# Expert phase: releasing the gathered-row buffers early through a small copy of each tile's gate weights and destination rows, and fetching tiles one step further ahead

A Trainium2 kernel in raw Bass, reviewed for correctness before it was run.

## The reference

~~~python
import numpy as np
import jax
import jax.numpy as jnp
def _softmax(x, axis=-1):
    return jax.nn.softmax(x, axis=axis)
def _gelu(x):
    return jax.nn.gelu(x, approximate=True)
def _silu(x):
    return jax.nn.silu(x)
def _sigmoid(x):
    return jax.nn.sigmoid(x)
def _layernorm(x, axis=-1, eps=1e-05):
    m = jnp.mean(x, axis=axis, keepdims=True)
    v = jnp.var(x, axis=axis, keepdims=True)
    return (x - m) / jnp.sqrt(v + eps)
def _scatter_add(tgt, idx, src, axis=0):
    return tgt.at[idx].add(src)
def _segment_sum(src, seg, n):
    return jax.ops.segment_sum(src, seg, n)
kernel_name = 'mk_decoder_postln_d1_seqx_r4_9f4146'
def setup_inputs(seed: int=0):
    np.random.seed(seed)
    _w = jnp.asarray
    def _rec_inputs():
        import jax
        import jax.numpy as jnp
        _rk = jax.random.key(seed)
        x = 7.22e-05 + 1 * jax.random.normal(jax.random.fold_in(_rk, 1), (8, 512, 256), jnp.float32)
        _lenS = 512 - jax.random.randint(jax.random.fold_in(_rk, 7), (8,), 0, max(1, 512 // 4) + 1, jnp.int32)
        _lenS2 = 512 - jax.random.randint(jax.random.fold_in(_rk, 8), (8,), 0, max(1, 512 // 4) + 1, jnp.int32)
        _ctx_1024P = jax.random.normal(jax.random.fold_in(_rk, 11), (8, 16, 256), jnp.float32)
        _ctx_1024c = jax.random.dirichlet(jax.random.fold_in(_rk, 511), 0.3 * jnp.ones((16,), jnp.float32), (8, 512))
        _ctx_1024t = jnp.einsum('bsk,bkd->bsd', _ctx_1024c, _ctx_1024P)
        _ctx_1024t = _ctx_1024t * jax.lax.rsqrt(jnp.mean(jnp.square(_ctx_1024t)) + 1e-12) * 0.953939
        ctx_1024 = 4.13588e-05 + 0.999923 * (_ctx_1024t + 0.3 * jax.random.normal(jax.random.fold_in(_rk, 611), (8, 512, 256), jnp.float32))
        fside_BxSxS2_0 = -1.47943e-05 + 1.00017 * jax.random.normal(jax.random.fold_in(_rk, 12), (8, 512, 512), jnp.float32)
        return (x, ctx_1024, fside_BxSxS2_0)
    x, ctx_1024, fside_BxSxS2_0 = _rec_inputs()
    def _L0_attn_setup():
        import jax, jax.numpy as jnp
        import numpy as np
        LN_EPS = 1e-05
        NUM_HEAD = 16
        key = jax.random.key(seed)
        ks = jax.random.split(key, 10)
        B, S, E = (2, 512, 256)
        sc = 0.02
        return {'x': jax.random.normal(ks[0], (B, S, E), jnp.float32), 'wq': jax.random.normal(ks[1], (E, E), jnp.float32) * sc, 'bq': jax.random.normal(ks[2], (E,), jnp.float32) * sc, 'wk': jax.random.normal(ks[3], (E, E), jnp.float32) * sc, 'bk': jax.random.normal(ks[4], (E,), jnp.float32) * sc, 'wv': jax.random.normal(ks[5], (E, E), jnp.float32) * sc, 'bv': jax.random.normal(ks[6], (E,), jnp.float32) * sc, 'wo': jax.random.normal(ks[7], (E, E), jnp.float32) * sc, 'bo': jax.random.normal(ks[8], (E,), jnp.float32) * sc, 'gamma': jnp.ones((E,), jnp.float32), 'beta': jnp.zeros((E,), jnp.float32)}
    _L0_attn_all = _L0_attn_setup()
    _L0_attn_in = {k: v for k, v in _L0_attn_all.items() if k in ('wq', 'bq', 'wk', 'bk', 'wv', 'bv', 'wo', 'bo', 'gamma', 'beta')}
    del _L0_attn_all
    def _L0_xattn_setup():
        import jax, jax.numpy as jnp
        import numpy as np
        D = 256
        key = jax.random.key(seed)
        ks = jax.random.split(key, 13)
        B, S, d = (4, 512, D)
        inp = {'q_in': jax.random.normal(ks[0], (B, S, d), jnp.float32), 'k_in': jax.random.normal(ks[1], (B, S, d), jnp.float32), 'v_in': jax.random.normal(ks[2], (B, S, d), jnp.float32), 'phi_risk': jax.random.normal(ks[3], (B, S, S), jnp.float32), 'phi_prio': jax.random.normal(ks[4], (B, S, S), jnp.float32), 'phi_impl': jax.random.normal(ks[5], (B, S, S), jnp.float32), 'Wq': jax.random.normal(ks[6], (d, d), jnp.float32) / np.sqrt(d), 'bq': jax.random.normal(ks[7], (d,), jnp.float32) * 0.01, 'Wk': jax.random.normal(ks[8], (d, d), jnp.float32) / np.sqrt(d), 'bk': jax.random.normal(ks[9], (d,), jnp.float32) * 0.01, 'Wv': jax.random.normal(ks[10], (d, d), jnp.float32) / np.sqrt(d), 'bv': jax.random.normal(ks[11], (d,), jnp.float32) * 0.01, 'beta_risk': jnp.float32(0.1), 'beta_prio': jnp.float32(0.1), 'beta_impl': jnp.float32(0.1)}
        return inp
    _L0_xattn_all = _L0_xattn_setup()
    _L0_xattn_in = {k: v for k, v in _L0_xattn_all.items() if k in ('Wq', 'bq', 'Wk', 'bk', 'Wv', 'bv', 'beta_risk', 'beta_prio', 'beta_impl')}
    del _L0_xattn_all
    def _L0_ffn_setup():
        import jax, jax.numpy as jnp
        import numpy as np
        TOP_K = 2
        key = jax.random.key(seed)
        ks = jax.random.split(key, 6)
        B, T, H, E, F = (2, 512, 256, 8, 1024)
        s = 0.02
        return {'hidden_states': jax.random.normal(ks[0], (B, T, H), dtype=jnp.float32), 'router_w': jax.random.normal(ks[1], (E, H), dtype=jnp.float32) * s, 'w1': jax.random.normal(ks[2], (E, F, H), dtype=jnp.float32) * s, 'b1': jax.random.normal(ks[3], (E, F), dtype=jnp.float32) * s, 'w2': jax.random.normal(ks[4], (E, H, F), dtype=jnp.float32) * s, 'b2': jax.random.normal(ks[5], (E, H), dtype=jnp.float32) * s}
    _L0_ffn_all = _L0_ffn_setup()
    _L0_ffn_in = {k: v for k, v in _L0_ffn_all.items() if k in ('router_w', 'w1', 'b1', 'w2', 'b2')}
    del _L0_ffn_all
    return {'x': x, 'ctx_1024': ctx_1024, 'fside_BxSxS2_0': fside_BxSxS2_0, 'L0_attn_wq': _L0_attn_in['wq'], 'L0_attn_bq': _L0_attn_in['bq'], 'L0_attn_wk': _L0_attn_in['wk'], 'L0_attn_bk': _L0_attn_in['bk'], 'L0_attn_wv': _L0_attn_in['wv'], 'L0_attn_bv': _L0_attn_in['bv'], 'L0_attn_wo': _L0_attn_in['wo'], 'L0_attn_bo': _L0_attn_in['bo'], 'L0_attn_gamma': _L0_attn_in['gamma'], 'L0_attn_beta': _L0_attn_in['beta'], 'L0_xattn_Wq': _L0_xattn_in['Wq'], 'L0_xattn_bq': _L0_xattn_in['bq'], 'L0_xattn_Wk': _L0_xattn_in['Wk'], 'L0_xattn_bk': _L0_xattn_in['bk'], 'L0_xattn_Wv': _L0_xattn_in['Wv'], 'L0_xattn_bv': _L0_xattn_in['bv'], 'L0_xattn_beta_risk': _L0_xattn_in['beta_risk'], 'L0_xattn_beta_prio': _L0_xattn_in['beta_prio'], 'L0_xattn_beta_impl': _L0_xattn_in['beta_impl'], 'L0_ffn_router_w': _L0_ffn_in['router_w'], 'L0_ffn_w1': _L0_ffn_in['w1'], 'L0_ffn_b1': _L0_ffn_in['b1'], 'L0_ffn_w2': _L0_ffn_in['w2'], 'L0_ffn_b2': _L0_ffn_in['b2']}
def reference(x, ctx_1024, fside_BxSxS2_0, L0_attn_wq, L0_attn_bq, L0_attn_wk, L0_attn_bk, L0_attn_wv, L0_attn_bv, L0_attn_wo, L0_attn_bo, L0_attn_gamma, L0_attn_beta, L0_xattn_Wq, L0_xattn_bq, L0_xattn_Wk, L0_xattn_bk, L0_xattn_Wv, L0_xattn_bv, L0_xattn_beta_risk, L0_xattn_beta_prio, L0_xattn_beta_impl, L0_ffn_router_w, L0_ffn_w1, L0_ffn_b1, L0_ffn_w2, L0_ffn_b2):
    import jax
    import jax.numpy as jnp
    def _L0_attn_ref(x, wq, bq, wk, bk, wv, bv, wo, bo, gamma, beta):
        import jax, jax.numpy as jnp
        import numpy as np
        LN_EPS = 1e-05
        NUM_HEAD = 16
        B, S, E = x.shape
        H = NUM_HEAD
        D = E // H
        Q = x @ wq + bq
        K = x @ wk + bk
        V = x @ wv + bv
        Q = Q.reshape(B * H, S, D)
        K = K.reshape(B * H, S, D)
        V = V.reshape(B * H, S, D)
        scores = jnp.einsum('bqd,bkd->bqk', Q, K) / jnp.sqrt(jnp.float32(D))
        attn = jax.nn.softmax(scores, axis=-1)
        ctx = jnp.einsum('bqk,bkd->bqd', attn, V)
        ctx = ctx.reshape(B, S, E)
        out = ctx @ wo + bo
        out = out + x
        mu = jnp.mean(out, axis=-1, keepdims=True)
        var = jnp.var(out, axis=-1, keepdims=True)
        out = (out - mu) * jax.lax.rsqrt(var + LN_EPS) * gamma + beta
        return out
    def _L0_xattn_ref(q_in, k_in, v_in, phi_risk, phi_prio, phi_impl, Wq, bq, Wk, bk, Wv, bv, beta_risk, beta_prio, beta_impl):
        import jax, jax.numpy as jnp
        import numpy as np
        D = 256
        d = q_in.shape[-1]
        scale = jnp.asarray(d, q_in.dtype) ** (-0.5)
        Q = q_in @ Wq.T + bq
        K = k_in @ Wk.T + bk
        V = v_in @ Wv.T + bv
        att = jnp.einsum('bsd,btd->bst', Q, K) * scale
        att = att + beta_risk * phi_risk + beta_prio * phi_prio - beta_impl * phi_impl
        w = jax.nn.softmax(att, axis=-1)
        return jnp.einsum('bst,btd->bsd', w, V)
    def _L0_ffn_ref(hidden_states, router_w, w1, b1, w2, b2):
        import jax, jax.numpy as jnp
        import numpy as np
        TOP_K = 2
        x = hidden_states
        router_logits = jnp.einsum('bth,eh->bte', x, router_w)
        topk_values, topk_indices = jax.lax.top_k(router_logits, TOP_K)
        topk_weights = jax.nn.softmax(topk_values.astype(jnp.float32), axis=-1).astype(x.dtype)
        h1 = jnp.einsum('bth,efh->btef', x, w1) + b1
        h1 = jax.nn.gelu(h1, approximate=False)
        expert_outputs = jnp.einsum('btef,ehf->bteh', h1, w2) + b2
        gather_idx = topk_indices[..., None]
        topk_expert_outputs = jnp.take_along_axis(expert_outputs, gather_idx, axis=2)
        mixed_output = jnp.sum(topk_expert_outputs * topk_weights[..., None], axis=2)
        return mixed_output
    x = _layernorm(x + _L0_attn_ref(x, L0_attn_wq, L0_attn_bq, L0_attn_wk, L0_attn_bk, L0_attn_wv, L0_attn_bv, L0_attn_wo, L0_attn_bo, L0_attn_gamma, L0_attn_beta), axis=-1)
    x = _layernorm(x + _L0_xattn_ref(x, ctx_1024, ctx_1024, fside_BxSxS2_0, fside_BxSxS2_0, fside_BxSxS2_0, L0_xattn_Wq, L0_xattn_bq, L0_xattn_Wk, L0_xattn_bk, L0_xattn_Wv, L0_xattn_bv, L0_xattn_beta_risk, L0_xattn_beta_prio, L0_xattn_beta_impl), axis=-1)
    x = _layernorm(x + _L0_ffn_ref(x, L0_ffn_router_w, L0_ffn_w1, L0_ffn_b1, L0_ffn_w2, L0_ffn_b2), axis=-1)
    return x
_drawn_inputs = setup_inputs
def setup_inputs(seed=0):
    import zlib
    import numpy as np
    out = dict(_drawn_inputs(seed))
    spreads = {'L0_attn_gamma': (1.0, 0.2), 'L0_attn_beta': (0.0, 0.1)}
    factors = {'fside_BxSxS2_0': 7.779,
     'L0_attn_wq': 8.0,
     'L0_attn_bq': 8.0,
     'L0_attn_wk': 8.0,
     'L0_attn_bk': 8.0,
     'L0_attn_wv': 8.0,
     'L0_attn_bv': 8.0,
     'L0_attn_wo': 8.0,
     'L0_attn_bo': 18.269,
     'L0_xattn_bq': 27.168,
     'L0_xattn_bk': 64.0,
     'L0_xattn_bv': 5.149,
     'L0_ffn_b1': 8.0,
     'L0_ffn_b2': 3.862}
    for name, (base, spread) in spreads.items():
        noise = np.random.default_rng([zlib.crc32(name.encode()), seed]).standard_normal(out[name].shape)
        drawn = base * np.exp(spread * noise) if base else spread * noise
        out[name] = jnp.asarray(drawn.astype(out[name].dtype))
    for name, factor in factors.items():
        out[name] = (out[name] * factor).astype(out[name].dtype)
    return out
~~~

## The kernel before

This version passed the check below.

Parts that the change does not touch are left out, as marked.

~~~python
from contextlib import ExitStack
import concourse.bass as bass
from concourse import mybir
F32 = mybir.dt.float32
BF16 = mybir.dt.bfloat16
FP16 = mybir.dt.float16
I32 = mybir.dt.int32
U32 = mybir.dt.uint32
ALU = mybir.AluOpType
ACT = mybir.ActivationFunctionType
AX = mybir.AxisListType
P = 128
E = 256
ET = E // P
HEADS = 4
HT = 32
G = 16
D = 16
S = 512
NJ = S // P
B = 8
T = B * S
UNITS = T // P
QB = S // P
TERMS = 6
KROWS = TERMS * D
VW = 50
NE = 8
FF = 1024
FC = FF // P
REGION = T + P
XW = E + 2
TILES = (2 * T + NE * (P - 1)) // P
DUMP = T
LAST = 4
GROUPS = UNITS // LAST
EPS = 1e-5
# ... lines 38 to 47 left out
def at(count):
    if not isinstance(count, Count):
        return count
    return count.add if isinstance(count.base, int) else count.base * count.mul + count.add
class Unit:
    def __init__(self, base, off, total=UNITS):
        self.base, self.off, self.total = base, off, total
        self.r = off % 4
        self.n = Count(base, 4, off)
        self.b = Count(base, 1, off // 4)
    def plus(self, k):
        return Unit(self.base, self.off + k, self.total)
    def fixed(self):
        return isinstance(self.base, int)
    def real(self):
        return not self.fixed() or 0 <= self.off < self.total
    def among_first(self, k):
        return self.fixed() and self.off < k
    def first(self):
        return self.fixed() and self.off == 0
def build_decoder(nc, a, out):
    ctx = ExitStack()
    with ctx:
        def sb(name, shape, dt):
            return ctx.enter_context(nc.sbuf_tensor("b_" + name, shape, dt))
        def ps(name, shape, dt):
            return ctx.enter_context(nc.psum_tensor("p_" + name, shape, dt))
        def sem(name):
            return ctx.enter_context(nc.semaphore("s_" + name))
        sorted_x = nc.dram_tensor("sorted_x", (NE * REGION + P, XW), F32).ap()
        sums = nc.dram_tensor("sums", (T + P, E), F32).ap()
# ... lines 79 to 145 left out
        x1t = sb("x1t", [P, ET, P], F32)
        qxt = sb("qxt", [P, ET, P], F32)
        kx = sb("kx", [P, 2 * ET * S], F32)
        vx = sb("vx", [P, 2 * QB * E], F32)
        nmx5 = sb("nmx5", [P, 2], F32)
        sum5 = sb("sum5", [P, 2], F32)
        y2 = sb("y2", [P, E], F32)
        pl = sb("pl", [P, 2, 2, XW], F32)
        x2t = sb("x2t", [P, ET, P], F32)
        lg = sb("lg", [P, NE], F32)
        top = sb("top", [P, 8], F32)
        topi = sb("topi", [P, 8], U32)
        topf = sb("topf", [P, 2], F32)
        oh = sb("oh", [P, 2, NE], F32)
        chosen = sb("chosen", [P, NE], BF16)
        gate = sb("gate", [P, 3], F32)
        base = sb("base", [P, NE], F32)
        ohb = sb("ohb", [P, 2, NE], F32)
        slotf = sb("slotf", [P, 2], F32)
        slot = sb("slot", [P, 2, 2], U32)
        cnt = sb("cnt", [P, NE], F32)
        w1 = arena1
        b1 = sb("b1", [P, NE * FC], F32)
        b2 = phi[:, :, :].rearrange("p u s -> p (u s)")
        pad = sb("pad", [P, XW], F32)
        iotap = sb("iotap", [P, 2], F32)
        starts = sb("starts", [P, NE], F32)
        padf = sb("padf", [P, NE], F32)
        padto = sb("padto", [P, NE], U32)
        cnt_i = sb("cnt_i", [1, 2, NE], I32)
        plan = sb("plan", [1, 4, NE], F32)
        tiles = sb("tiles", [1, TILES], F32)
        past = kx[0:1, 0:TILES * NE].rearrange("p (t e) -> p t e", e=NE)
        jump = kx[0:1, TILES * NE:2 * TILES * NE].rearrange("p (t e) -> p t e", e=NE)
        tabf = sb("tabf", [1, 3, TILES], F32)
        table = sb("table", [1, 2, TILES], I32)
        xg = sb("xg", [P, 4, XW], F32)
        w1f = arenaf[:, :].rearrange("p (a f) -> p a f", a=2)
        xgt = x1t, x2t
        hidden = [kx[:, 0:FC * P], kx[:, FC * P:2 * FC * P]]
        bw = sb("bw", [P, E], F32)
        yo = vx[:, 0:2 * E].rearrange("p (a e) -> p a e", a=2)
        tot = arena1[:, 0:UNITS * E].rearrange("p (u e) -> p u e", e=E)
        fout = arena1[:, UNITS * E:2 * UNITS * E].rearrange("p (u e) -> p u e", e=E)
        fst = sb("fst", [P, 2, LAST, 6], F32)
        fmv = sb("fmv", [P, 2, LAST, 2], F32)
        fve = sb("fve", [P, 2, LAST], F32)
        frs = sb("frs", [P, 2, LAST], F32)
        fnb = sb("fnb", [P, 2, LAST], F32)
        pm = ps("pm", [P, 2, S], F32)
        pe_ = ps("pe", [P, 2, S], F32)
        pv = ps("pv", [P, 2, S], F32)
        pz = ps("pz", [P, 2, S], F32)
        def zb(bank):
            return pz[:, bank, :].bitcast(BF16)
        VEND = 2 * NJ * VW
        mrow_t = pv[:, 0, VEND:VEND + P // 2].bitcast(BF16)
        scores8 = pv[:, 1, VEND:VEND + NE]
        prefix = pv[:, 1, VEND + NE:VEND + 2 * NE]
        totals = pv[:, 1, VEND + 2 * NE:VEND + 3 * NE]
        s_wf = sem("first_weights_loaded")
        s_w = sem("weights_loaded")
        s_k = sem("constants_made")
        s_c2 = sem("coef_made")
        s_xt = [sem(f"xt_loaded{g}") for g in range(4)]
        s_xp = [sem(f"x_phi_loaded{g}") for g in range(4)]
        s_pqk = sem("proj_qk_done")
        s_pvv = sem("proj_v_done")
        s_q32 = sem("q32_written")
        s_h = sem("high_parts")
        s_r = sem("first_rest")
        s_m = sem("middle_parts")
        s_xv = sem("value_parts")
        s_rep = sem("parts_replicated")
        s_tr = sem("stack_transposed")
# ... lines 221 to 245 left out
        s_x1te = sem("x1t_written")
        s_qt = sem("qx_done")
        s_qte = sem("qx_written")
        s_kt = sem("kx_done")
        s_kte = sem("kx_written")
        s_vt = sem("vx_done")
        s_vte = sem("vx_written")
        s_ph = sem("phi_scaled")
        s_s = sem("cross_scores")
        s_t = sem("cross_max")
        s_e5 = sem("cross_exp")
        s_pt = sem("cross_p_transposed")
        s_pte = sem("cross_pt_written")
        s_pv5 = sem("cross_values")
        s_l5 = sem("ln5_steps")
        s_rs5 = sem("rstd5")
        s_x2 = sem("x2_written")
        s_pl2 = sem("x2_second_copy")
        s_x2d = [sem(f"x2_stored{g}") for g in range(2)]
        s_x2t = sem("x2_transposed")
        s_x2te = sem("x2t_written")
        s_rt = sem("router_done")
        s_rc = sem("choice_steps")
        s_e2 = sem("gate_exp")
        s_pf = sem("prefix_done")
        s_rd = sem("slot_steps")
        s_sc = [sem(f"rows_scattered{g}") for g in range(2)]
        s_w1 = sem("w1_loaded")
        s_w2 = sem("w2_loaded")
        s_b = sem("expert_biases_loaded")
        s_pad = sem("pad_steps")
        s_padd = sem("pads_written")
        s_plan = sem("plan_steps")
        s_tab = sem("table_written")
        s_fx = [sem(f"tile_loaded{g}") for g in range(4)]
        s_ft = sem("tile_transposed")
        s_fxt = sem("tile_t_written")
        s_fw = sem("w1_fetched")
        s_fh = sem("hidden_banks")
        s_fg = sem("gelu_banks")
        s_fy = sem("expert_out")
        s_fb = sem("bias_weighted")
        s_fo = sem("result_written")
        s_fs = sem("results_scattered")
        s_rl = [sem(f"sums_loaded{g}") for g in range(GROUPS)]
        s_ln = sem("last_ln_steps")
        s_nb = sem("last_bias")
        s_lr = sem("last_rstd")
        s_ly = sem("first_half_normalised")
        s_la = sem("second_half_normalised")
        s_out = sem("output_stored")
        block = ctx.enter_context(nc.Block())
        first_loads = [(wqkv[:], a["wqkv"]), (bqkv[:], a["bqkv"].partition_broadcast(P))]
        loads = [
            (wo[:], a["wo"]), (wqx[:], a["wqx"]), (wkx[:], a["wkx"]), (wvx[:], a["wvx"]),
            (rw[:], a["rw"]), (bo[:], a["bo"].partition_broadcast(P)),
            (gamma[:], a["gamma"].partition_broadcast(P)), (beta[:], a["beta"].partition_broadcast(P)),
            (bvx[:], a["bvx"].partition_broadcast(P)), (bqx[:], a["bqx"]), (bkx[:], a["bkx"]),
            (betas[:, 0:1], a["beta_risk"].partition_broadcast(P)),
            (betas[:, 1:2], a["beta_prio"].partition_broadcast(P)),
            (betas[:, 2:3], a["beta_impl"].partition_broadcast(P)),
        ]
        NLOADS = 16 * len(loads)
        NCONST = 16
        STACKS = [8, 11, 12, 13]
        LEADS = dict(front=3, peak=2, row=1, soft=0, attn=-1, cross=-2, route=-3)
        def stages(i):
            return {name: Unit(i.base[name] if i.looped else 0, i.off + lead) for name, lead in LEADS.items()}
        def shared(u):
            return u.fixed() and UNITS - 2 <= u.off < UNITS
        class Iteration:
            def __init__(self, base, off):
                self.base, self.off, self.looped = base, off, base is not None
        def own(eng, b, most=6):
            copy = eng.alloc_register(f"stage_base{nc.next_id()}")
            eng.reg_mov(copy, b)
            return eng.snap(copy, min_val=1, max_val=most)
        def run(eng, iteration):
# ... lines 324 to 329 left out
            for n in range(28, 35):
                iteration(stages(Iteration(None, n)), n == 28)
        def run_tiles(eng, iteration):
            for n in range(-1, 4):
                iteration(Unit(0, n, TILES))
            with eng.Fori(1, (TILES - 2) // 4) as b:
                base = own(eng, b, (TILES - 2) // 4 - 1)
                for r in range(4):
                    iteration(Unit(base, r, TILES))
            for n in range(4 * ((TILES - 2) // 4), TILES + 1):
                iteration(Unit(0, n, TILES))
        @block.sync
        def _(sp):
            def load_t(u):
                if not u.real():
                    return
                if not (u.among_first(4)):
                    sp.wait_ge(s_vt, at(u.n - 3))
                sp.dma_start(xt[:, u.r], a["xt"][bass.ds(at(u.n), 1)].rearrange("o p e t -> p (o e) t")).then_inc(s_xt[u.r], 16)
                sp.dma_start(ct[:, u.r], a["ct"][bass.ds(at(u.n), 1)].rearrange("o p e t -> p (o e) t")).then_inc(s_xt[u.r], 16)
            with nc.allow_non_contiguous_dma(reason="bias columns"):
                for dst, src in first_loads:
                    sp.dma_start(dst, src).then_inc(s_wf, 16)
                load_t(Unit(0, 0))
                for dst, src in loads:
                    sp.dma_start(dst, src).then_inc(s_w, 16)
            def iteration(st_, _):
                load_t(st_["front"].plus(1))
                i = st_["soft"]
                if i.real():
                    if not (i.among_first(4)):
                        sp.wait_ge(s_ph, at(i.n - 3))
                    sp.dma_start(xin[:, i.r], a["x"][bass.ds(at(i.n), 1)].rearrange("o t e -> (o t) e")).then_inc(s_xp[i.r], 16)
                    sp.dma_start(phi[:, i.r], a["phi"][bass.ds(at(i.n), 1)].rearrange("o t e -> (o t) e")).then_inc(s_xp[i.r], 16)
                u = st_["route"]
                if u.real():
                    sp.wait_ge(s_x2, at(u.n + 1))
                    sp.dma_start(sums[bass.ds(at(u.n) * P, P), :], pl[:, u.r % 2, 0, 0:E]).then_inc(s_x2d[u.r % 2], 16)
                u = st_["row"]
                if u.real():
# ... lines 370 to 374 left out
                if u.real():
                    sp.wait_ge(s_xv, at(u.n + 1))
                    sp.nop(nofuse=True)
                    if not (u.among_first(4)):
                        sp.wait_ge(s_pv, at(4 * u.n - 12))
                    for hh in range(HEADS):
# ... lines 381 to 390 left out
                iteration(st_, entry)
                soft = st_["soft"]
                if not soft.fixed():
                    return
                if soft.off == UNITS - 3:
                    sp.wait_ge(s_vt, UNITS)
                    sp.wait_ge(s_tr, 4 * UNITS)
                    for g in range(4):
                        sp.wait_ge(s_vs[g], 256 * UNITS // 4)
                    load_w1(0, 1, 2, 3)
                if soft.off == UNITS - 2:
                    sp.wait_ge(s_mxq, 16 * UNITS)
                    sp.wait_ge(s_qkt, 16 * (UNITS - 2))
                    load_w1(4)
                    load_w2(6)
                if soft.off == UNITS - 1:
                    sp.wait_ge(s_pv, 4 * UNITS - 3)
                    load_w2(0)
                    sp.wait_ge(s_pv, 4 * UNITS - 2)
                    load_w2(1, 4)
                    sp.wait_ge(s_qkt, 16 * UNITS)
                    load_w1(5)
                    load_w2(7)
                if soft.off == UNITS:
                    sp.wait_ge(s_pv, 4 * UNITS - 1)
                    load_w2(2)
                    sp.wait_ge(s_pv, 4 * UNITS)
                    load_w1(6)
                    load_w2(3, 5)
            load_w1(7)
            sp.dma_start(b1[:].rearrange("p (e c) -> p e c", e=NE), a["b1"]).then_inc(s_b, 16)
            run(sp, with_weights)
            sp.wait_ge(s_ph, UNITS)
            sp.dma_start(b2[:], a["b2"].partition_broadcast(P)).then_inc(s_b, 16)
            def fetch(t):
                if not t.real():
                    return
                if not t.among_first(4):
                    sp.wait_ge(s_fs, at(16 * t.n - 48))
                row = sp.value_load(table[0:1, 0, bass.ds(at(t.n), 1)], min_val=0, max_val=NE * REGION)
                expert = sp.value_load(table[0:1, 1, bass.ds(at(t.n), 1)], min_val=0, max_val=NE - 1)
                sp.wait_ge(s_padd, expert * 16 + 48)
                sp.dma_start(xg[:, t.r, :], sorted_x[bass.ds(row, P), :]).then_inc(s_fx[t.r], 16)
            sp.wait_ge(s_tab, 1)
            for g in range(2):
                sp.wait_ge(s_sc[g], 32 * UNITS // 2)
            fetch(Unit(0, 0, TILES))
            run_tiles(sp, lambda t: fetch(t.plus(2)))
            sp.wait_ge(s_fs, 16 * TILES)
            for g in range(GROUPS):
                sp.dma_start(tot[:, g * LAST:(g + 1) * LAST, :], sums[g * LAST * P:(g + 1) * LAST * P, :].rearrange("(u t) e -> t u e", t=P)).then_inc(s_rl[g], 16)
            for g in range(GROUPS):
                sp.wait_ge(s_ly, g + 1)
                sp.wait_ge(s_la, g + 1)
                sp.dma_start(out[g * LAST:(g + 1) * LAST].rearrange("u t e -> t u e"), fout[:, g * LAST:(g + 1) * LAST, :]).then_inc(s_out, 16)
            sp.wait_ge(s_out, 16 * GROUPS)
        @block.gpsimd
        def _(pool):
            for t, v in ((identf, 0.0), (identb, 0.0), (before, 1.0), (onesb, 1.0), (half, -0.5)):
                pool.memset(t[:], v).then_inc(s_k, 1)
            pool.memset(xv[:, :, 3 * D:3 * D + 1], 1.0).then_inc(s_k, 1)
            pool.memset(xv[:, :, 3 * D + 1:VW], 0.0).then_inc(s_k, 1)
            pool.memset(pad[:], 0.0).then_inc(s_k, 1)
            pool.iota(starts[:], [[REGION, NE]], base=0, channel_multiplier=0, allow_small_or_imprecise_dtypes=True)
            pool.iota(iotap[:], [[DUMP, 2]], base=0, channel_multiplier=1, allow_small_or_imprecise_dtypes=True)
            pool.iota(tiles[:], [[1, TILES]], base=0, channel_multiplier=0, allow_small_or_imprecise_dtypes=True)
            pool.iota(iota8[:], [[1, NE]], base=0, channel_multiplier=0, allow_small_or_imprecise_dtypes=True)
            pool.iota(cnt[:], [[REGION, NE]], base=0, channel_multiplier=0, allow_small_or_imprecise_dtypes=True)
            pool.iota(ids[:], [[0, 2]], base=0, channel_multiplier=1, allow_small_or_imprecise_dtypes=True).then_inc(s_k, 1)
            pool.wait_ge(s_k, NCONST - 3)
            for t in (identf, identb):
                pool.affine_select(out=t[:], in_=t[:], compare_op=ALU.not_equal, fill=1.0, base=0,
                                   pattern=[[-1, P]], channel_multiplier=1).then_inc(s_k, 1)
            pool.affine_select(out=before[:], in_=before[:], compare_op=ALU.is_ge, fill=0.0, base=-1,
                               pattern=[[1, P]], channel_multiplier=-1).then_inc(s_k, 1)
            pool.wait_ge(s_w, NLOADS)
            pool.wait_ge(s_k, NCONST)
            def rstd(which, ready, count, done):
                pool.wait_ge(ready, at(count))
                pool.tensor_tensor(rs[:, which:which + 1], ve[:, which:which + 1], half[:], ALU.pow).then_inc(done, 1)
            def iteration(st_, _):
                soft, attn, route = st_["soft"], st_["attn"], st_["route"]
                if route.real():
                    rstd(2, s_l5, 5 * route.n + 5, s_rs5)
                for k in range(16):
# ... lines 476 to 481 left out
                        c0 = (hh * NJ + j) * S
                        pool.wait_ge(s_exp, at(16 * soft.n + k + 1))
                        pool.tensor_tensor(low[:, c0:c0 + S], prob[:, c0:c0 + S], prob_hi[:, 2 * c0 + 1:2 * c0 + 2 * S:2],
                                           ALU.subtract).then_inc(s_lo, 1)
                    if k == 4 and attn.real():
                        pool.wait_ge(s_xp[attn.r], at(32 * attn.b + 32))
                        if not attn.first():
                            pool.wait_ge(s_x1, at(attn.n))
                        pool.tensor_tensor(xb[:, 0, :], xin[:, attn.r, :], bo[:], ALU.add).then_inc(s_xb, 1)
                        pool.tensor_tensor(xb[:, 1, :], xin[:, attn.r, :], beta[:], ALU.add).then_inc(s_xb, 1)
                    if k == 13 and route.real():
                        pool.wait_ge(s_rd, at(7 * route.n + 7))
                        pool.wait_ge(s_pl2, at(route.n + 1))
                        g = route.r % 2
                        pool.nop(nofuse=True)
                        for c in range(2):
                            pool.indirect_dma_start(sorted_x, bass.IndirectOffsetOnAxis(ap=slot[:, g, c:c + 1], axis=0),
                                                    pl[:, g, c, :], None, bounds_check=NE * REGION + P - 1).then_inc(s_sc[g], 16)
            pool.wait_ge(s_pad, 1)
            pool.dma_start(sorted_x[NE * REGION:NE * REGION + P, :], pad[:]).then_inc(s_padd, 16)
            pool.dma_start(sums[DUMP:DUMP + P, :], pad[:, 0:E]).then_inc(s_padd, 16)
            run(pool, iteration)
            pool.wait_ge(s_pad, 3)
            for e in range(NE):
                pool.wait_ge(s_padd, 16 * (e + 2))
                pool.indirect_dma_start(sorted_x, bass.IndirectOffsetOnAxis(ap=padto[:, e:e + 1], axis=0),
                                        pad[:], None, bounds_check=NE * REGION + P - 1).then_inc(s_padd, 16)
            pool.wait_ge(s_padd, 16 * (NE + 2))
            for g in range(2):
                pool.wait_ge(s_x2d[g], 16 * UNITS // 2)
            def scatter(t):
                t = t.plus(-1)
                if t.real():
                    pool.wait_ge(s_fo, at(t.n + 1))
                    if not t.first():
                        pool.wait_ge(s_fs, at(16 * t.n))
                    pool.nop(nofuse=True)
                    pool.indirect_dma_start(sums, bass.IndirectOffsetOnAxis(ap=xg[:, t.r, E + 1:E + 2].bitcast(U32), axis=0),
                                            yo[:, t.r % 2, :], None, bounds_check=T + P - 1, compute_op=ALU.add).then_inc(s_fs, 16)
            run_tiles(pool, scatter)
            for g in range(GROUPS):
                pool.wait_ge(s_ln, 3 * g + 3)
                pool.tensor_tensor(frs[:, g % 2, :], fve[:, g % 2, :], half[:].to_broadcast([P, LAST]), ALU.pow).then_inc(s_lr, 1)
        @block.tensor
        def _(pe):
            pe.wait_ge(s_wf, 32)
            pe.wait_ge(s_k, NCONST)
            read = {}
            def wait_low(u, chunks):
                if shared(u):
                    pe.wait_ge(s_lo, 16 * (UNITS - 2) + 8 * (u.off - UNITS + 2) + chunks // 2)
                    pe.wait_ge(s_lod, 8 * (u.off - UNITS + 2) + chunks // 2)
                else:
                    pe.wait_ge(s_lo, at(16 * u.n + chunks))
            def bank(z, reader, count):
                if z in read:
                    pe.wait_ge(read[z][0], at(read[z][1]))
                read[z] = (reader, count)
            def side(k, st_):
                front, peak, row, attn = st_["front"], st_["peak"], st_["row"], st_["attn"]
                cross, route = st_["cross"], st_["route"]
                if k == 0 and front.real():
                    pe.wait_ge(s_xt[front.r], at(32 * front.b + 32))
                    bank(0, s_q32, 2 * front.n + 1)
                    for e in range(ET):
                        last = nc.tensor.matmul(pz[:, 0, :], xt[:, front.r, e, :], wqkv[:, e, 0:2 * E], start=e == 0, stop=e == ET - 1)
                    last.then_inc(s_pqk, 1)
                if k == 1 and front.real():
                    bank(1, s_q32, 2 * front.n + 2)
                    for e in range(ET):
                        last = nc.tensor.matmul(pz[:, 1, 0:E], xt[:, front.r, e, :], wqkv[:, e, 2 * E:3 * E], start=e == 0, stop=e == ET - 1)
                    last.then_inc(s_pvv, 1)
                if k == 2 and cross.real():
                    pe.wait_ge(s_x1, at(cross.n + 1))
                    bank(0, s_x1te, cross.n + 1)
# ... lines 557 to 585 left out
                if k == 6 and cross.real():
# ... lines 587 to 589 left out
                    for e in range(ET):
                        last = nc.tensor.matmul(pz[:, 0, :], qxt[:, e, :], kx[:, bass.ds(par * (ET * S) + e * S, S)], start=e == 0, stop=e == ET - 1)
                    last.then_inc(s_s, 1)
                if k == 7 and attn.real():
# ... lines 594 to 632 left out
                if k == 14 and cross.real():
# ... lines 634 to 637 left out
                    for j in range(QB):
                        last = nc.tensor.matmul(pz[:, 0, 0:E], p5t[:, j, :], vx[:, bass.ds(par * (QB * E) + j * E, E)], start=j == 0, stop=j == QB - 1)
                    last.then_inc(s_pv5, 1)
                if k == 15 and peak.real():
# ... lines 642 to 645 left out
            def iteration(st_, entry):
                peak, soft = st_["peak"], st_["soft"]
                if entry:
                    read[0] = (s_l5, 5 * st_["cross"].plus(-1).n + 2)
                    read[1] = (s_vte, st_["peak"].plus(-1).n + 1)
                for k in range(16):
                    hh, j = divmod(k, NJ)
# ... lines 653 to 692 left out
            def tile(t):
                n = t.plus(1)
                if n.real():
                    pe.wait_ge(s_fx[n.r], at(16 * n.b + 16))
                    if not n.among_first(2):
                        pe.wait_ge(s_fxt, at(n.n - 1))
                    for e in range(ET):
                        last = nc.tensor.transpose(pz[:, n.r % 2, e * P:e * P + P], xg[:, n.r, e * P:e * P + P], identf[:])
                    last.then_inc(s_ft, 1)
                if t.real():
# ... lines 703 to 706 left out
                    for c in range(FC):
                        if c % 4 == 0 and not t.among_first(2):
                            pe.wait_ge(s_fg, at(2 * t.n - 3 + c // 4))
                        for e in range(ET):
# ... lines 711 to 713 left out
                        if c % 4 == 3:
                            last.then_inc(s_fh, 1)
                o = t.plus(-1)
                if o.real():
                    expert = pe.value_load(table[0:1, 1, bass.ds(at(o.n), 1)], min_val=0, max_val=NE - 1)
                    if not o.among_first(2):
                        pe.wait_ge(s_fo, at(o.n - 1))
                    for c in range(FC):
                        if c % 4 == 0:
                            pe.wait_ge(s_fg, at(2 * o.n + 1 + c // 4))
                        last = nc.tensor.matmul(pv[:, o.r % 2, 0:E], hidden[o.r % 2][:, c * P:c * P + P],
                                                arena2[:, bass.ds(expert * (FC * E) + c * E, E)], start=c == 0, stop=c == FC - 1)
                    last.then_inc(s_fy, 1)
            run_tiles(pe, tile)
        @block.scalar
        def _(act):
# ... lines 730 to 736 left out
            def side(k, st_):
                front, peak, row, attn = st_["front"], st_["peak"], st_["row"], st_["attn"]
                cross, route = st_["cross"], st_["route"]
                if k == 5 and row.real():
                    act.wait_ge(s_mt, at(row.n + 1))
                    if not row.first():
                        act.wait_ge(s_mr[row.plus(-1).r], at(48 * row.plus(-1).b + 48))
                    act.activation(mrow[0:48, :], mrow_t[0:48, :], ACT.Copy).then_inc(s_mrow, 1)
                if k == 3 and route.real():
                    act.wait_ge(s_x2, at(route.n + 1))
                    act.activation(pl[:, route.r % 2, 1, 0:E], pl[:, route.r % 2, 0, 0:E], ACT.Copy).then_inc(s_pl2, 1)
                if k == 3 and front.real():
                    act.wait_ge(s_q32, at(2 * front.n + 2))
                    if not front.first():
                        before_ = front.plus(-1)
                        act.wait_ge(s_tr, at(4 * front.n))
                        act.wait_ge(s_vs[before_.r], at(256 * before_.b + 256))
# ... lines 754 to 778 left out
                if k == 6 and peak.real():
                    if peak.first():
                        act.wait_ge(s_w, NLOADS)
                    act.wait_ge(s_kt, at(peak.n + 1))
                    if not peak.among_first(8) and peak.r == 0:
                        act.wait_ge(s_s, at(4 * peak.b - 4))
                    par = at(peak.b) % 2
                    for m in range(ET):
                        last = act.activation(kx[:, bass.ds(par * (ET * S) + m * S + peak.r * P, P)], pz[:, 1, m * P:m * P + P],
                                              ACT.Identity, bias=bkx[:, m:m + 1])
                    last.then_inc(s_kte, 1)
# ... lines 790 to 834 left out
            def tile(t):
                if not t.real():
                    return
                expert = act.value_load(table[0:1, 1, bass.ds(at(t.n), 1)], min_val=0, max_val=NE - 1)
                if not t.among_first(2):
                    act.wait_ge(s_fy, at(t.n - 1))
                for c in range(FC):
                    if c % 4 == 0:
                        act.wait_ge(s_fh, at(2 * t.n + 1 + c // 4))
                    last = act.activation(hidden[t.r % 2][:, c * P:c * P + P], (pm, pe_)[t.r % 2][:, c // 4, (c % 4) * P:(c % 4) * P + P],
                                          ACT.Gelu, bias=b1[:, bass.ds(expert * FC + c, 1)])
                    if c % 4 == 3:
                        last.then_inc(s_fg, 1)
            run_tiles(act, tile)
            for g in range(GROUPS):
                act.wait_ge(s_nb, g + 1)
# ... lines 851 to 855 left out
        def _(dve):
            for g in range(4):
                dve.memset(ks[g][KROWS:KROWS + 3, :], 1.0).then_inc(s_k, 1)
            dve.wait_ge(s_k, NCONST)
            dve.tensor_copy(pad[:, E + 1:E + 2].bitcast(I32), iotap[:, 1:2]).then_inc(s_pad, 1)
            dve.wait_ge(s_wf, 32)
            def groups(t):
# ... lines 863 to 881 left out
            def prompt(k, st_):
# ... lines 883 to 889 left out
                if k == 0 and row.real():
                    dve.wait_ge(s_vt, at(row.n + 1))
                    par = at(row.b) % 2
                    dve.tensor_tensor(vx[:, bass.ds(par * (QB * E) + row.r * E, E)], pz[:, 1, 0:E], bvx[:], ALU.add).then_inc(s_vte, 1)
                if k == 0 and cross.real():
                    dve.wait_ge(s_rs2, at(cross.n + 1))
                    if not cross.among_first(2):
                        dve.wait_ge(s_x1t, at(cross.n - 1))
                    dve.tensor_scalar(x1[:, cross.r % 2, :], z1[:], mv[:, 1, 0:1], rs[:, 1:2], ALU.subtract, ALU.mult).then_inc(s_x1, 1)
# ... lines 899 to 904 left out
                if k == 2 and route.real():
                    g = route.r % 2
                    dve.wait_ge(s_rs5, at(route.n + 1))
                    if not (route.among_first(2)):
                        old = route.plus(-2)
                        uses = 2 * old.b + old.r // 2
                        dve.wait_ge(s_x2d[g], at(16 * uses + 16))
# ... lines 912 to 940 left out
            def side(k, st_):
# ... lines 942 to 990 left out
                if k == 12 and route.real():
# ... lines 992 to 1006 left out
                    dve.tensor_tensor(pl[:, g, 1, E:E + 1], gate[:, 1:2], pl[:, g, 0, E:E + 1], ALU.mult).then_inc(s_rd, 1)
                    dve.tensor_copy(pl[:, g, :, E + 1].bitcast(I32), ids[:]).then_inc(s_rd, 1)
                    dve.tensor_scalar(ids[:], ids[:], float(P), None, ALU.add)
                if k == 13 and attn.real():
# ... lines 1011 to 1050 left out
            step(4)
            dve.tensor_scalar(plan[:, 3, :], plan[:, 1, :], -float(P), float(REGION), ALU.mult, ALU.add).then_inc(s_plan, 1)
            dve.tensor_copy(plan[:, 2, 0:1], plan[:, 1, 0:1]).then_inc(s_plan, 1)
            for e in range(1, NE):
                step(5 + e)
                dve.tensor_tensor(plan[:, 2, e:e + 1], plan[:, 2, e - 1:e], plan[:, 1, e:e + 1], ALU.add).then_inc(s_plan, 1)
            n0 = 5 + NE
            step(n0)
            tb = tiles[:].unsqueeze(2).to_broadcast([1, TILES, NE])
            dve.tensor_tensor(past[:], tb, plan[:, 2:3, :].to_broadcast([1, TILES, NE]), ALU.is_ge).then_inc(s_plan, 1)
            step(n0 + 1)
            dve.tensor_tensor(jump[:], past[:], plan[:, 3:4, :].to_broadcast([1, TILES, NE]), ALU.mult).then_inc(s_plan, 1)
            dve.tensor_reduce(tabf[:, 0, :], past[:], AX.X, ALU.add).then_inc(s_plan, 1)
            step(n0 + 2)
            dve.tensor_reduce(tabf[:, 1, :], jump[:], AX.X, ALU.add).then_inc(s_plan, 1)
            step(n0 + 4)
            dve.scalar_tensor_tensor(out=tabf[:, 2, :], in0=tiles[:], scalar=float(P), in1=tabf[:, 1, :], op0=ALU.mult, op1=ALU.add).then_inc(s_plan, 1)
            dve.tensor_scalar(table[:, 1, :], tabf[:, 0, :], float(NE - 1), None, ALU.min)
            step(n0 + 5)
            dve.tensor_scalar(table[:, 0, :], tabf[:, 2, :], float(NE * REGION), None, ALU.min).then_inc(s_tab, 1)
            dve.wait_ge(s_tab, 1)
            dve.wait_ge(s_w1, 16 * NE)
            dve.wait_ge(s_b, 32)
            def prepare(n):
                if not n.real():
                    return
                expert = dve.value_load(table[0:1, 1, bass.ds(at(n.n), 1)], min_val=0, max_val=NE - 1)
                if not n.among_first(2):
                    dve.wait_ge(s_fh, at(2 * n.n - 2))
                dve.tensor_copy(w1f[:, n.r % 2, :], w1[:, bass.ds(expert * (ET * FF), ET * FF)]).then_inc(s_fw, 1)
                dve.wait_ge(s_ft, at(n.n + 1))
                dve.tensor_copy(xgt[n.r % 2][:], pz[:, n.r % 2, 0:E].rearrange("p (e t) -> p e t", e=ET)).then_inc(s_fxt, 1)
            def tile(t):
                prepare(t.plus(1))
                o = t.plus(-1)
                if o.real():
                    expert = dve.value_load(table[0:1, 1, bass.ds(at(o.n), 1)], min_val=0, max_val=NE - 1)
                    w = xg[:, o.r, E:E + 1]
                    if not o.first():
                        dve.wait_ge(s_fo, at(o.n))
                    dve.tensor_scalar(bw[:], b2[:, bass.ds(expert * E, E)], w, None, ALU.mult).then_inc(s_fb, 1)
                    dve.wait_ge(s_fb, at(o.n + 1))
                    dve.wait_ge(s_fy, at(o.n + 1))
                    if not o.among_first(2):
                        dve.wait_ge(s_fs, at(16 * o.n - 16))
                    dve.scalar_tensor_tensor(out=yo[:, o.r % 2, :], in0=pv[:, o.r % 2, 0:E], scalar=w, in1=bw[:],
                                             op0=ALU.mult, op1=ALU.add).then_inc(s_fo, 1)
            run_tiles(dve, tile)
            for g in range(GROUPS + 1):
                if g < GROUPS:
                    i = g % 2
                    dve.wait_ge(s_rl[g], 16)
                    if g >= 2:
                        dve.wait_ge(s_la, g - 1)
                    for u in range(LAST):
                        last = dve.bn_stats(fst[:, i, u, :], tot[:, g * LAST + u, :])
                    last.then_inc(s_ln, 1)
                    dve.wait_ge(s_ln, 3 * g + 1)
                    for u in range(LAST):
                        last = dve.bn_aggr(fmv[:, i, u, :], fst[:, i, u, :])
                    last.then_inc(s_ln, 1)
                    dve.wait_ge(s_ln, 3 * g + 2)
                    dve.tensor_scalar(fve[:, i, :], fmv[:, i, :, 1], EPS, None, ALU.add).then_inc(s_ln, 1)
                if g > 0:
                    g, i = g - 1, (g - 1) % 2
                    dve.wait_ge(s_lr, g + 1)
                    dve.scalar_tensor_tensor(out=fnb[:, i, :], in0=fmv[:, i, :, 0], scalar=-1.0, in1=frs[:, i, :],
                                             op0=ALU.mult, op1=ALU.mult).then_inc(s_nb, 1)
                    for u in range(LAST // 2):
                        last = dve.tensor_scalar(fout[:, g * LAST + u, :], tot[:, g * LAST + u, :], fmv[:, i, u, 0:1], frs[:, i, u:u + 1],
                                                 ALU.subtract, ALU.mult)
                    last.then_inc(s_ly, 1)
    return nc
def kernel(**inputs):
    import numpy as np
    import concourse.bacc as bacc
    from concourse.bass_utils import run_bass_kernel_spmd
    def units_transposed(x):
        return x.reshape(UNITS, P, ET, P).transpose(0, 3, 2, 1)
    def weight(w):
        return w.reshape(ET, P, -1).transpose(1, 0, 2)
    g = {k: np.asarray(v) for k, v in inputs.items()}
    arrays = {
        "x": g["x"].reshape(UNITS, P, E),
        "xt": units_transposed(g["x"]),
# ... lines 1136 to 1160 left out
    for name, x in arrays.items():
        sent[f"in_{name}"] = np.ascontiguousarray(x)
        tensors[name] = nc.dram_tensor(f"in_{name}", x.shape, mybir.dt.from_np(x.dtype), kind="ExternalInput").ap()
    out = nc.dram_tensor("out_x", (UNITS, P, E), F32, kind="ExternalOutput").ap()
# ... lines 1165 to 1168 left out
~~~

## The change

A gathered tile in `xg` used to stay occupied until its scatter into `sums` had finished, because the last two columns hold the gate weight and the destination row. The change copies those two columns into a small buffer `kept` once the tile has been transposed, and counts the copies in `s_fm`. The gate multiply and the scatter read `kept`, so the load of a new tile waits only for the copy made four tiles earlier. The sync engine can then run the gather three tiles ahead instead of two.

~~~diff
--- before.py
+++ after.py
@@ -179,8 +179,9 @@
         jump = kx[0:1, TILES * NE:2 * TILES * NE].rearrange("p (t e) -> p t e", e=NE)
         tabf = sb("tabf", [1, 3, TILES], F32)
         table = sb("table", [1, 2, TILES], I32)
         xg = sb("xg", [P, 4, XW], F32)
+        kept = sb("kept", [P, 4, 2], F32)
         w1f = arenaf[:, :].rearrange("p (a f) -> p a f", a=2)
         xgt = x1t, x2t
         hidden = [kx[:, 0:FC * P], kx[:, FC * P:2 * FC * P]]
         bw = sb("bw", [P, E], F32)
@@ -279,8 +280,9 @@
         s_tab = sem("table_written")
         s_fx = [sem(f"tile_loaded{g}") for g in range(4)]
         s_ft = sem("tile_transposed")
         s_fxt = sem("tile_t_written")
+        s_fm = sem("tile_weights_kept")
         s_fw = sem("w1_fetched")
         s_fh = sem("hidden_banks")
         s_fg = sem("gelu_banks")
         s_fy = sem("expert_out")
@@ -424,19 +426,20 @@
             sp.dma_start(b2[:], a["b2"].partition_broadcast(P)).then_inc(s_b, 16)
             def fetch(t):
                 if not t.real():
                     return
-                if not t.among_first(4):
-                    sp.wait_ge(s_fs, at(16 * t.n - 48))
                 row = sp.value_load(table[0:1, 0, bass.ds(at(t.n), 1)], min_val=0, max_val=NE * REGION)
                 expert = sp.value_load(table[0:1, 1, bass.ds(at(t.n), 1)], min_val=0, max_val=NE - 1)
                 sp.wait_ge(s_padd, expert * 16 + 48)
+                if not t.among_first(4):
+                    sp.wait_ge(s_fm, at(t.n - 3))
                 sp.dma_start(xg[:, t.r, :], sorted_x[bass.ds(row, P), :]).then_inc(s_fx[t.r], 16)
             sp.wait_ge(s_tab, 1)
             for g in range(2):
                 sp.wait_ge(s_sc[g], 32 * UNITS // 2)
             fetch(Unit(0, 0, TILES))
-            run_tiles(sp, lambda t: fetch(t.plus(2)))
+            fetch(Unit(0, 1, TILES))
+            run_tiles(sp, lambda t: fetch(t.plus(3)))
             sp.wait_ge(s_fs, 16 * TILES)
             for g in range(GROUPS):
                 sp.dma_start(tot[:, g * LAST:(g + 1) * LAST, :], sums[g * LAST * P:(g + 1) * LAST * P, :].rearrange("(u t) e -> t u e", t=P)).then_inc(s_rl[g], 16)
             for g in range(GROUPS):
@@ -515,9 +518,9 @@
                     pool.wait_ge(s_fo, at(t.n + 1))
                     if not t.first():
                         pool.wait_ge(s_fs, at(16 * t.n))
                     pool.nop(nofuse=True)
-                    pool.indirect_dma_start(sums, bass.IndirectOffsetOnAxis(ap=xg[:, t.r, E + 1:E + 2].bitcast(U32), axis=0),
+                    pool.indirect_dma_start(sums, bass.IndirectOffsetOnAxis(ap=kept[:, t.r, 1:2].bitcast(U32), axis=0),
                                             yo[:, t.r % 2, :], None, bounds_check=T + P - 1, compute_op=ALU.add).then_inc(s_fs, 16)
             run_tiles(pool, scatter)
             for g in range(GROUPS):
                 pool.wait_ge(s_ln, 3 * g + 3)
@@ -1084,9 +1087,9 @@
                 prepare(t.plus(1))
                 o = t.plus(-1)
                 if o.real():
                     expert = dve.value_load(table[0:1, 1, bass.ds(at(o.n), 1)], min_val=0, max_val=NE - 1)
-                    w = xg[:, o.r, E:E + 1]
+                    w = kept[:, o.r, 0:1]
                     if not o.first():
                         dve.wait_ge(s_fo, at(o.n))
                     dve.tensor_scalar(bw[:], b2[:, bass.ds(expert * E, E)], w, None, ALU.mult).then_inc(s_fb, 1)
                     dve.wait_ge(s_fb, at(o.n + 1))
@@ -1094,8 +1097,11 @@
                     if not o.among_first(2):
                         dve.wait_ge(s_fs, at(16 * o.n - 16))
                     dve.scalar_tensor_tensor(out=yo[:, o.r % 2, :], in0=pv[:, o.r % 2, 0:E], scalar=w, in1=bw[:],
                                              op0=ALU.mult, op1=ALU.add).then_inc(s_fo, 1)
+                n = t.plus(1)
+                if n.real():
+                    dve.tensor_copy(kept[:, n.r, :].bitcast(I32), xg[:, n.r, E:E + 2].bitcast(I32)).then_inc(s_fm, 1)
             run_tiles(dve, tile)
             for g in range(GROUPS + 1):
                 if g < GROUPS:
                     i = g % 2
~~~

## The check

The check is the build for the chip, then a run in the instruction-level simulator with its race detector on. The run must end, and the outputs must be finite and agree with the reference within bounds. The ways it can end:

A. it passes
B. a data race: two accesses to the same memory (SBUF, PSUM or DRAM) that nothing orders, a PSUM bank conflict among them
C. a semaphore race: a wait that different increments can meet, or an increment or clear that is not ordered with a wait and can change what the wait sees
D. deadlock or hang: instructions wait on each other for ever, whether the build finds the cycle, the simulator stops, or the run times out
E. NaN or inf turns up in an output or on the way
F. wrong values: finite, but they differ from the reference by more than the check allows
G. a read of memory that was never written or still holds another tile's data, or an access out of bounds
H. the build refuses the kernel: no space, an operand or instruction that the hardware rules do not allow, or a check of the builder such as low-precision accumulation
I. the chip stops the program with an error

## The review, before the run

The risks are the reuse of `xg`, the life of `kept` and the shifted fetch schedule. TILES is (8192 + 1016) // 128 = 71.

**Fetch schedule.** Tiles 0 and 1 are fetched explicitly. Static trips -1..3 fetch 2..6. The loop, b = 1..16, covers trips 4..67 and fetches 7..70. The tail trips give 71..74, which `real()` drops. The largest table index is 4·16 + 6 = 70, in bounds. Every tile is fetched once.

**`xg` reuse.** Fetch t waits for `s_fm >= t-3`, so tiles 0..t-4 have been copied. The copy of tile n follows `dve.wait_ge(s_ft, at(n.n + 1))` in `prepare`, so the PE transposes of that slot are done too. No other reader of `xg` remains. Safe.

**`s_fx`.** The load of t-4 was awaited by PE before `s_ft`, so no two loads on one semaphore are in flight together. Safe.

**`kept` overwritten.** Slot n%4 was last read by scatter n-4. The write of n comes after the output part for o = n-2, which waits for `s_fs >= 16·(n-3)`, so scatters 0..n-4 are complete. Scatters are serialised by `s_fs`. Safe for every n >= 4.

**`kept` read by Pool.** Scatter t waits for `s_fo >= t+1`. The matching `yo` write follows the copy on Vector, and in-order completion carries it. The code already relies on that for `table[:, 1, :]`, which is written without an increment before `s_tab`. Safe.

**`kept` read by Vector.** This is a new same-engine write-then-read, and no Vector wait on `s_fm` exists. For o >= 1 the existing `dve.wait_ge(s_fo, at(o.n))` helps: `yo(o-1)` is issued in trip o, after `kept(o)` in trip o-1. But that wait is under `if not o.first()`.

For o = 0 the Vector order is:
- Trip -1: `w1f(0)`, wait `s_ft>=1`, `xgt(0)`, `kept(0)`.
- Trip 0: `w1f(1)`, wait `s_ft>=2`, `xgt(1)`, `kept(1)`.
- Trip 1: wait `s_fh>=2`, `w1f(2)`, wait `s_ft>=3`, `xgt(2)`, then `bw` with `w = kept[:, 0, 0:1]`.

None of these waits proves that `kept(0)` finished. `s_fh = 2` needs only tile 0's weights and transposed rows, both issued before `kept(0)`. `s_ft = 3` needs `s_fxt >= 1`, also earlier, and fetch 2 waits on no `s_fm`. PE's need for `s_fxt >= 2` comes only after those transposes.

The old code read `xg`, which a DMA wrote and `s_ft` ordered, so the first trip needed nothing. The Trainium skill's "VectorE: DVE Perf Modes" says program order alone does not make a same-engine read-after-write safe, a per-partition scalar included. It also says one intervening Vector op hides the effect on silicon. Five intervene here, so the values should be right, but a detector that follows semaphores would see an unordered pair. Elsewhere this kernel waits for such pairs, as in `dve.wait_ge(s_fb, at(o.n + 1))` and every `step(...)`.

**Deadlock.** Fetch t needs Vector trip t-5, which needs PE trip t-5 and hence fetch t-4. Its scatter wait reaches only t-8. No cycle.

**Numerics.** Row ids stay below 2^24. If the int32 copy goes through fp32, weight bits lose at most 32 units, about 4e-6 relative. Harmless.

**Space and shapes.** `kept` costs 32 bytes per partition and one semaphore is added. Aliasing suggests SBUF is tight, and part of the allocation is not shown. The two-column slices and bitcasts match existing usage.

Least trusted: the first read of `kept[:, o.r, 0:1]`, on the trip where `o.first()` skips the wait.

Chances: A 36, B 53, C 2, D 2, E 1, F 2, G 1, H 3, I 0.

Forecast: B.

## The result

The version failed with a data race.

~~~text
RaceCondition: Single-core race (core 0)
READ(b_kept) without proper synchronization with prior op WRITE(b_kept) which is DVE instruction #2544, but this READ is only synchronized with DVE instructions through #2543.
Prior Instruction I-12013 : DVE TensorCopy out=[dt.int32@b_kept_set:[[8, 128], [1, 2]]] in=[dt.int32@b_xg_set+256:[[1032, 128], [1, 2]]]  update:S[s_tile_weights_kept]++1
Current Instruction I-12061 : DVE TensorScalarPtr out=[dt.float32@b_bw_set:[[256, 128], [1, 256]]] in=[dt.float32@b_phi_set:R[DVE_tmp_12066][[2048, 128], [1, 256]], dt.float32@b_kept_set:[[8, 128], [1, 1]]] op0=AluOpType.mult reverse0=False op1=AluOpType.bypass reverse1=False apply_transpose=False is_tensor_scalar_addr=False is_scalar_tensor_tensor=False is_tensor_tensor_scan=False negate_second_output=False  update:S[s_bias_weighted]++1
~~~

## The repair

A later version passed the same check. Against the failing version:

~~~diff
--- before.py
+++ after.py
@@ -1083,30 +1083,32 @@
                 dve.tensor_copy(w1f[:, n.r % 2, :], w1[:, bass.ds(expert * (ET * FF), ET * FF)]).then_inc(s_fw, 1)
                 dve.wait_ge(s_ft, at(n.n + 1))
                 dve.tensor_copy(xgt[n.r % 2][:], pz[:, n.r % 2, 0:E].rearrange("p (e t) -> p e t", e=ET)).then_inc(s_fxt, 1)
             def tile(t):
                 prepare(t.plus(1))
                 o = t.plus(-1)
                 if o.real():
                     expert = dve.value_load(table[0:1, 1, bass.ds(at(o.n), 1)], min_val=0, max_val=NE - 1)
                     w = kept[:, o.r, 0:1]
+                    dve.wait_ge(s_fm, at(o.n + 1))
                     if not o.first():
                         dve.wait_ge(s_fo, at(o.n))
                     dve.tensor_scalar(bw[:], b2[:, bass.ds(expert * E, E)], w, None, ALU.mult).then_inc(s_fb, 1)
                     dve.wait_ge(s_fb, at(o.n + 1))
                     dve.wait_ge(s_fy, at(o.n + 1))
                     if not o.among_first(2):
                         dve.wait_ge(s_fs, at(16 * o.n - 16))
                     dve.scalar_tensor_tensor(out=yo[:, o.r % 2, :], in0=pv[:, o.r % 2, 0:E], scalar=w, in1=bw[:],
                                              op0=ALU.mult, op1=ALU.add).then_inc(s_fo, 1)
                 n = t.plus(1)
                 if n.real():
-                    dve.tensor_copy(kept[:, n.r, :].bitcast(I32), xg[:, n.r, E:E + 2].bitcast(I32)).then_inc(s_fm, 1)
+                    dve.tensor_copy(kept[:, n.r, 0:1], xg[:, n.r, E:E + 1])
+                    dve.tensor_copy(kept[:, n.r, 1:2].bitcast(I32), xg[:, n.r, E + 1:E + 2].bitcast(I32)).then_inc(s_fm, 1)
             run_tiles(dve, tile)
             for g in range(GROUPS + 1):
                 if g < GROUPS:
                     i = g % 2
                     dve.wait_ge(s_rl[g], 16)
                     if g >= 2:
                         dve.wait_ge(s_la, g - 1)
                     for u in range(LAST):
                         last = dve.bn_stats(fst[:, i, u, :], tot[:, g * LAST + u, :])
~~~

## Which parts matter

Each of these was run through the same check:

- only the part of the repair at lines 1092 to 1092 (from `if not o.first():`) of the failing version: passed the check
- only the part of the repair at lines 1103 to 1103 (from `dve.tensor_copy(kept[:, n.r, :].bitcast(I32), xg[:, n.r, E:E + 2].bitc`) of the failing version: failed with a data race, as before

## Why

**The fault.** The Vector engine now writes `kept` and reads it back, and on the first output trip nothing orders the two. The write is `dve.tensor_copy(kept[:, n.r, :].bitcast(I32), xg[:, n.r, E:E + 2].bitcast(I32)).then_inc(s_fm, 1)`. The read is the `bw` multiply, whose scalar is `w = kept[:, o.r, 0:1]`. Only the sync engine waited on `s_fm`, in `fetch`. The Vector engine relied on older waits, and the one that covers the later tiles stands under `if not o.first():`; for tile 0 its count would be 0, so it would prove nothing there.

**The order of events.** In code order the Vector engine does this:
- Trip -1: `w1f` of tile 0, wait `s_ft >= 1`, `xgt` of tile 0, copy of tile 0 into `kept` slot 0.
- Trip 0: `w1f`, `xgt` and `kept` of tile 1.
- Trip 1: wait `s_fh >= 2`, `w1f` of tile 2, wait `s_ft >= 3`, `xgt` of tile 2, then `bw` for tile 0.

The wait `s_ft >= 3` proves that the transposes of tile 2 are done. Those transposes waited for `s_fxt >= 1`, which is the `xgt` copy of tile 0. That copy is the Vector instruction just before the copy into `kept`. Hence the tool's numbers: the write is "DVE instruction #2544" and the read is "only synchronized with DVE instructions through #2543", one short. The load of tile 2 waits on no `s_fm`, because `among_first(4)` skips that wait, so no indirect path supplies the missing step.

The printed operands agree. Both name `b_kept_set` with no offset, which is slot 0, and the copy's source `b_xg_set+256` is columns 256 and 257 of `xg` slot 0. The first use of that slot is tile 0.

From tile 1 on, `dve.wait_ge(s_fo, at(o.n))` waits for the `yo` write of tile o-1. That write is issued in trip o, after tile o was copied in trip o-1, so the pair is covered.

**Why the older version passed.** There `w` was a slice of `xg`, written by a DMA. The tensor engine waited for that DMA on `s_fx` before it raised `s_ft`, and the Vector engine waits on `s_ft` in `prepare`.

**The repair.** The line that matters is `dve.wait_ge(s_fm, at(o.n + 1))`. The copy of tile o raises `s_fm` to o+1, so the wait holds until the producer has completed. It cannot block for ever, since that copy stands in trip o-1 and the wait in trip o+1. It is a cure: it adds the missing edge from writer to reader. That line alone passed the check.

Splitting the copy into a float copy and an int32 copy has no part in it. Alone it failed with the same race. The single int32 copy passed once the wait was in.

**Not settled.** The same wait placed only on the first output trip should be enough, by the argument above (not run). Whether the int32 copy changes any low bits of the gate weight is not shown; the passing run with the wait alone shows only that the result stays within bounds. The tensor engine's lines 703 to 706 are left out, but the tool's count through #2543 rules out a further edge from them.

## On a chip

Probably no harm in practice, though nothing shown ran it on a chip. The Trainium skill's "VectorE: DVE Perf Modes" reports stale per-partition scalars when a Vector instruction reads what the one directly before it wrote without a semaphore, and says one intervening Vector instruction removes the effect; by the code, five stand between this copy and this read. The order is therefore a matter of spacing, not a guarantee, and a shorter distance could bring real stale weights.

## The review in hindsight

The forecast was right, with the right buffer, trip and cause. The deciding step was to ask, for the new write and read on one engine, which wait proves the write complete: "None of these waits proves that `kept(0)` finished."

It traced `s_fh >= 2` and `s_ft >= 3` back to tile 0's transposed rows, written by the instruction just before the copy. That is exactly the gap the tool prints between #2543 and #2544. It also saw that the old operand was one "which a DMA wrote and `s_ft` ordered", so the skipped wait under `o.first()` had been harmless before the change.

It separated what a chip would likely do from what the detector would follow, and did not let the five intervening instructions close the suspicion. No real flaw appears in the parts the runs touch. The 36 left on A was a doubt about the detector, which the kernel's own waits, such as `dve.wait_ge(s_fb, at(o.n + 1))`, already argued against.

## What to carry to other kernels

When an operand moves from a buffer that a DMA or another engine fills to one that the reading engine fills itself, look again for the wait on the new producer. The old waits were placed for the old producer and need not order the new one, and program order on the Vector engine does not count as one. Check the first trip separately wherever a wait sits under a first-trip exemption: the exemption was justified by the old data flow. A new semaphore should be waited on by every reader of the data it announces, unless another wait or an explicit drain provably covers that reader.
